# A change to a kernel

A Trainium2 kernel in Tile for eight cores. Each change is traced through the code before it is run; then its result is given, and at the end why.

## The reference

~~~python
import numpy as np
import jax
import jax.numpy as jnp
def _softmax(x, axis=-1):
    return jax.nn.softmax(x, axis=axis)
def _gelu(x):
    return jax.nn.gelu(x, approximate=True)
def _silu(x):
    return jax.nn.silu(x)
def _sigmoid(x):
    return jax.nn.sigmoid(x)
def _layernorm(x, axis=-1, eps=1e-05):
    m = jnp.mean(x, axis=axis, keepdims=True)
    v = jnp.var(x, axis=axis, keepdims=True)
    return (x - m) / jnp.sqrt(v + eps)
def _scatter_add(tgt, idx, src, axis=0):
    return tgt.at[idx].add(src)
def _segment_sum(src, seg, n):
    return jax.ops.segment_sum(src, seg, n)
kernel_name = 'mk_recurrent_d1_jaxref_r4_894da2'
def setup_float32(seed: int=0):
    np.random.seed(seed)
    _w = jnp.asarray
    def _L0_attn_setup():
        import jax, jax.numpy as jnp
        import numpy as np
        HIDDEN = 512
        KEY = 512
        EPS = 1e-05
        key = jax.random.key(0)
        k1, k2, k3 = jax.random.split(key, 3)
        B, S = (4, 512)
        x = jax.random.normal(k1, (B, S, HIDDEN), dtype=jnp.float32)
        bq = 1.0 / np.sqrt(HIDDEN)
        qkv = jax.random.uniform(k2, (HIDDEN, KEY * 3), minval=-bq, maxval=bq, dtype=jnp.float32)
        bo = 1.0 / np.sqrt(KEY)
        o_proj = jax.random.uniform(k3, (KEY, HIDDEN), minval=-bo, maxval=bo, dtype=jnp.float32)
        gamma = jnp.ones((HIDDEN,), dtype=jnp.float32)
        beta = jnp.zeros((HIDDEN,), dtype=jnp.float32)
        return {'x': x, 'qkv': qkv, 'o_proj': o_proj, 'gamma': gamma, 'beta': beta}
    _L0_attn_in = _L0_attn_setup()
    def _L0_ffn_setup():
        import jax, jax.numpy as jnp
        import numpy as np
        from jax import lax
        E = 8
        K = 2
        D = 512
        H = 352
        NS = 2
        B, T = (2, 512)
        EPS = 1e-20
        HS = H * NS
        def _silu(v):
            return v * jax.nn.sigmoid(v)
        key = jax.random.key(0)
        ks = jax.random.split(key, 8)
        s = 0.02
        return {'x': jax.random.normal(ks[0], (B, T, D), jnp.float32), 'router_w': jax.random.normal(ks[1], (E, D), jnp.float32) * 0.006, 'wg': jax.random.normal(ks[2], (E, D, H), jnp.float32) * s, 'wu': jax.random.normal(ks[3], (E, D, H), jnp.float32) * s, 'wd': jax.random.normal(ks[4], (E, H, D), jnp.float32) * s, 'sg': jax.random.normal(ks[5], (D, HS), jnp.float32) * s, 'su': jax.random.normal(ks[6], (D, HS), jnp.float32) * s, 'sd': jax.random.normal(ks[7], (HS, D), jnp.float32) * s}
    _L0_ffn_in = _L0_ffn_setup()
    _d = {'L0_attn_x': _L0_attn_in['x'], 'L0_attn_qkv': _L0_attn_in['qkv'], 'L0_attn_o_proj': _L0_attn_in['o_proj'], 'L0_attn_gamma': _L0_attn_in['gamma'], 'L0_attn_beta': _L0_attn_in['beta'], 'L0_ffn_router_w': _L0_ffn_in['router_w'], 'L0_ffn_wg': _L0_ffn_in['wg'], 'L0_ffn_wu': _L0_ffn_in['wu'], 'L0_ffn_wd': _L0_ffn_in['wd'], 'L0_ffn_sg': _L0_ffn_in['sg'], 'L0_ffn_su': _L0_ffn_in['su'], 'L0_ffn_sd': _L0_ffn_in['sd']}
    _x0 = _d['L0_attn_x']
    _d['L0_attn_x'] = jax.random.normal(jax.random.fold_in(jax.random.key(0), 1), (4, 1024, 512), dtype=_x0.dtype)
    del _x0
    return _d
def reference_float32(L0_attn_x, L0_attn_qkv, L0_attn_o_proj, L0_attn_gamma, L0_attn_beta, L0_ffn_router_w, L0_ffn_wg, L0_ffn_wu, L0_ffn_wd, L0_ffn_sg, L0_ffn_su, L0_ffn_sd):
    def _L0_attn_ref(x, qkv, o_proj, gamma, beta):
        import jax, jax.numpy as jnp
        import numpy as np
        HIDDEN = 512
        KEY = 512
        EPS = 1e-05
        residual = x
        mu = jnp.mean(x, axis=-1, keepdims=True)
        var = jnp.mean((x - mu) ** 2, axis=-1, keepdims=True)
        x_norm = (x - mu) / jnp.sqrt(var + EPS) * gamma + beta
        q = x_norm @ qkv[:, :KEY]
        k = x_norm @ qkv[:, KEY:2 * KEY]
        v = x_norm @ qkv[:, 2 * KEY:]
        scale = 1.0 / jnp.sqrt(jnp.float32(KEY))
        scores = jnp.einsum('bsk,btk->bst', q, k) * scale
        S_len = x.shape[1]
        causal = jnp.tril(jnp.ones((S_len, S_len), dtype=bool))
        scores = jnp.where(causal[None], scores, -jnp.inf)
        attn = jax.nn.softmax(scores, axis=-1)
        out = attn @ v
        out = out @ o_proj
        return out + residual
    def _L0_ffn_ref(x, router_w, wg, wu, wd, sg, su, sd):
        import jax, jax.numpy as jnp
        import numpy as np
        from jax import lax
        E = 8
        K = 2
        D = 512
        H = 352
        NS = 2
        B, T = (2, 512)
        EPS = 1e-20
        HS = H * NS
        def _silu(v):
            return v * jax.nn.sigmoid(v)
        b, t, d = x.shape
        xf = x.reshape(b * t, d)
        n = xf.shape[0]
        gates = jax.nn.softmax(xf @ router_w.T, axis=-1)
        topv, topi = lax.top_k(gates, K)
        masked = jnp.zeros_like(gates).at[jnp.arange(n)[:, None], topi].set(topv)
        masked = masked / (masked.sum(axis=-1, keepdims=True) + EPS)
        def step(acc, p):
            wg_e, wu_e, wd_e, g_e = p
            y = _silu(xf @ wg_e) * (xf @ wu_e) @ wd_e
            return (acc + y * g_e[:, None], None)
        routed, _ = lax.scan(step, jnp.zeros_like(xf), (wg, wu, wd, masked.T))
        shared = _silu(xf @ sg) * (xf @ su) @ sd
        return (routed + shared).reshape(b, t, d)
    x = L0_attn_x
    xn = _layernorm(x, axis=-1)
    s = _L0_attn_ref(xn, L0_attn_qkv, L0_attn_o_proj, L0_attn_gamma, L0_attn_beta)
    g = _silu(_L0_ffn_ref(xn, L0_ffn_router_w, L0_ffn_wg, L0_ffn_wu, L0_ffn_wd, L0_ffn_sg, L0_ffn_su, L0_ffn_sd))
    x = x + s * g
    return x
_drawn_inputs = setup_float32
def setup_float32(seed=0):
    import zlib
    import numpy as np
    out = dict(_drawn_inputs(seed))
    spreads = {'L0_attn_gamma': (1.0, 0.6), 'L0_attn_beta': (0.0, 0.8)}
    factors = {'L0_attn_qkv': 8.0,
     'L0_attn_o_proj': 8.0,
     'L0_ffn_router_w': 4.543,
     'L0_ffn_wg': 3.986,
     'L0_ffn_wu': 3.902,
     'L0_ffn_wd': 3.905}
    for name, (base, spread) in spreads.items():
        noise = np.random.default_rng([zlib.crc32(name.encode()), seed]).standard_normal(out[name].shape)
        drawn = base * np.exp(spread * noise) if base else spread * noise
        out[name] = jnp.asarray(drawn.astype(out[name].dtype))
    for name, factor in factors.items():
        out[name] = (out[name] * factor).astype(out[name].dtype)
    return out
def setup_inputs():
    return {k: jnp.asarray(v).astype(jnp.bfloat16) for k, v in setup_float32(0).items()}
def reference(**inputs):
    out = reference_float32(**{k: v.astype(jnp.float32) for k, v in inputs.items()})
    return jax.tree.map(lambda v: v.astype(jnp.bfloat16), out)
~~~

## The kernel

This version passes the check below. Parts that the changes do not touch are left out, as marked.

~~~python
import numpy as np
import concourse.bass as bass
import concourse.tile as tile
from concourse import mybir
from concourse.libnrt import (
    PhysicalAddress,
    get_dma_mask_from_physical,
    logical_to_physical_core_id,
)
from concourse.masks import make_identity
BF = mybir.dt.bfloat16
FH = mybir.dt.float16
F32 = mybir.dt.float32
I32 = mybir.dt.int32
U32 = mybir.dt.uint32
ALU = mybir.AluOpType
ACT = mybir.ActivationFunctionType
AX = mybir.AxisListType.X
PSUM = bass.MemoryType.PSUM
P = 128
D = 512
KT = 4
E = 8
H = 352
HS = 704
NJ = 4
EPS = 1e-5
NEG = -1e30
SCALE = 1.0 / float(np.sqrt(512.0))
HT = [(0, 128), (128, 128), (256, 96)]
C = 168
NS = C * E
DX = D + E
CR = C - 64
NY = (E + E // 2) * P
ST = [(i * 128, min(128, HS - i * 128)) for i in range(6)]
WB = 5
def input_shard_spec():
    return {"L0_attn_x": (("core_a", "core_b"), None, None)}
def kernel(tc, ins, outs):
# ... lines 41 to 44 left out
    sp, act, dve, pool, pe = nc.sync, nc.scalar, nc.vector, nc.gpsimd, nc.tensor
# ... lines 46 to 50 left out
    sel_tab = nc.inline_tensor(
        np.stack([np.tile(np.float32([[SCALE, 0.0, 1.0, 0.0]]), (P, 1)), np.tile(np.float32([[0.0, 1.0, 0.0, 1.0]]), (P, 1))])
# ... lines 53 to 56 left out
    xd = nc.dram_tensor("xn_rows", [NJ * P, DX], FH)
    yd = nc.dram_tensor("yd_slots", [NY + 1, D], BF)
    with (
        tc.sbuf_pool(name="const", bufs=1) as cp,
        tc.sbuf_pool(name="work", bufs=2) as wp,
        tc.tile_pool(name="ps1", bufs=8, space=PSUM) as ps1,
        tc.manual_schedule(engines={mybir.EngineType.PE, mybir.EngineType.Activation, mybir.EngineType.DVE}),
    ):
        def bank(shape, dt=F32):
            return ps1.tile(shape, dt, name="bank", tag="mm")
        fins = [cp.tile([P, D], BF, name=f"fin{j}") for j in range(NJ)]
        sg = cp.tile([P, KT, HS], BF, name="sg", tag="L0")
        su = cp.tile([P, KT, HS], BF, name="su", tag="L1")
        sd = cp.tile([P, 6, D], BF, name="sd", tag="L2")
        hS = cp.tile([P, 6, NJ * P], BF, name="hS", tag="L3")
        with tc.manual_schedule():
            wz = cp.tile([P, D], BF, name="wz")
            dve.memset(wz[:], 1.0)
            zt = cp.tile([P, DX], FH, name="zt")
            dve.memset(zt[:], 0.0)
            rw_sb = cp.tile([E, D], BF, name="rw_sb")
            act.dma_start(out=rw_sb[:], in_=ins["L0_ffn_router_w"][:, :])
            gam = cp.tile([P, KT], BF, name="gam")
            bet = cp.tile([P, KT], BF, name="bet")
            sel = cp.tile([P, 4], F32, name="sel")
            hsel = cp.tile([P, 1], F32, name="hsel")
            xv = x[0].rearrange("(j h p) d -> h p j d", j=NJ, h=2, p=P)
            x_own = [cp.tile([P, D], BF, name=f"x_own{j}") for j in range(NJ)]
            x_oth = cp.tile([P, NJ, D], BF, name="x_oth")
            wl = cp.tile([P, KT, D], BF, name="wl", tag="d4")
            wks = cp.tile([P, D], BF, name="wks")
            wos = cp.tile([P, KT, P], BF, name="wos")
            SA = 3 * P
            def load_shared(dst, name, c0, c1):
                sp.dma_start(out=dst[:, :, c0:c1], in_=ins[name][:, c0:c1].rearrange("(k p) h -> p k h", p=P))
            for j in range(NJ):
# ... lines 93 to 110 left out
            for e in range(E):
                wg.append(cp.tile([P, KT, H], BF, name="wg_", tag="wg", bufs=WB))
                wu.append(cp.tile([P, KT, H], BF, name="wu_", tag="wu", bufs=WB))
                wd.append(cp.tile([P, 3, D], BF, name="wd_", tag="wd", bufs=WB))
            def load_expert(e):
                d = sp.dma_start(out=wg[e][:], in_=ins["L0_ffn_wg"][e].rearrange("(k p) h -> p k h", p=P))
                if e == 1:
                    tc.add_manual_dep(d.ins, rows0.ins.name, mybir.DependencyInfo(mybir.DependencyClass.Sync, mybir.DependencyReason.DATA),
                                      reason="rows first")
                sp.dma_start(out=wu[e][:], in_=ins["L0_ffn_wu"][e].rearrange("(k p) h -> p k h", p=P))
                sp.dma_start(out=wd[e][:, 0:2, :], in_=ins["L0_ffn_wd"][e, 0:256, :].rearrange("(k p) h -> p k h", p=P))
                sp.dma_start(out=wd[e][0:96, 2, :], in_=ins["L0_ffn_wd"][e, 256:352, :])
            idb = cp.tile([P, P], BF, name="idb")
            make_identity(nc, idb[:])
            idh = cp.tile([P, P], FH, name="idh")
            dve.tensor_copy(idh[:], idb[:])
            mhalf = cp.tile([P, NJ], F32, name="mhalf")
            pool.memset(mhalf[:], -0.5)
            ones = cp.tile([P, P], BF, name="ones")
            pool.memset(ones[:], 1.0)
            ioe_i = cp.tile([P, E], I32, name="ioe_i")
            pool.iota(ioe_i[:], pattern=[[1, E]], base=0, channel_multiplier=0)
            rid_i = cp.tile([P, NJ], I32, name="rid_i")
            pool.iota(rid_i[:], pattern=[[P, NJ]], base=1, channel_multiplier=1)
            tri = cp.tile([P, P], BF, name="tri")
            pool.memset(tri[:], 1.0)
            pool.affine_select(out=tri[:], in_=tri[:], compare_op=ALU.is_gt, fill=0.0,
                               base=0, pattern=[[1, P]], channel_multiplier=-1)
            xs = cp.tile([P, NJ, DX], FH, name="xs")
            rid = cp.tile([P, NJ], FH, name="rid")
            pool.tensor_copy(rid[:], rid_i[:])
            iot_i = cp.tile([P, D], I32, name="iot_i", tag="a4")
            pool.iota(iot_i[:], pattern=[[1, D]], base=0, channel_multiplier=0)
            iot = cp.tile([P, D], FH, name="iot")
            pool.tensor_copy(iot[:], iot_i[:])
            ioe = cp.tile([P, E], F32, name="ioe")
            ioc = cp.tile([P, E], F32, name="ioc")
            dve.tensor_copy(ioe[:], ioe_i[:])
            dve.tensor_scalar(out=ioc[:], in0=ioe[:], scalar1=float(P), scalar2=None, op0=ALU.mult)
            iod = cp.tile([P, E], F32, name="iod")
            dve.tensor_scalar(out=iod[:], in0=ioe[:], scalar1=-64.0, scalar2=float(E * P - CR), op0=ALU.mult, op1=ALU.add)
            def transp(dst, src, ident, dt, eng):
                pt = bank([P, KT, P], dt)
                for k in range(KT):
                    pe.transpose(pt[:, k, :], src[:, k * P : (k + 1) * P], ident)
                if eng == "v":
                    dve.tensor_copy(dst, pt[:])
                else:
                    act.copy(dst, pt[:])
            def spin(n):
                pz = bank([P, D])
                for i in range(n):
                    pe.matmul(pz[:], lhsT=wz[:, 0:P], rhs=wz[:], start=True, stop=True)
            xn = xs[:, :, 0:D]
            gates = xs[:, :, D : D + E]
            rwT = cp.tile([P, KT, E], BF, name="rwT")
# ... lines 167 to 171 left out
            xrT = cp.tile([P, KT, NJ * P], BF, name="xrT", tag="a4")
# ... lines 173 to 182 left out
            sumw = cp.tile([P, E], F32, name="sumw")
            act.copy(sumw[:], plg[:, NJ, :])
            mv = cp.tile([P, 2, NJ, 2], F32, name="mv")
            ve = cp.tile([P, NJ], F32, name="ve")
            r1 = cp.tile([P, NJ], F32, name="r1")
            ve2 = cp.tile([P, 2, NJ], F32, name="ve2")
            rr = cp.tile([P, 2, NJ], F32, name="rr")
            nb = cp.tile([P, 2, NJ], F32, name="nb")
            def stats(w, j, src):
                st = wp.tile([P, 6], F32, name="st", bufs=4)
                dve.bn_stats(st[:], src)
                dve.bn_aggr(mv[:, w, j, :], st[:])
            def norm1(h):
                s2 = slice(2 * h, 2 * h + 2)
                dve.tensor_scalar(out=ve[:, s2], in0=mv[:, 0, s2, 1], scalar1=EPS, scalar2=None, op0=ALU.add)
                pool.tensor_tensor(out=r1[:, s2], in0=ve[:, s2], in1=mhalf[:, 0:2], op=ALU.pow)
            def xnorm(j):
                dve.tensor_scalar(out=xn[:, j, :], in0=x_own[j][:], scalar1=mv[:, 0, j, 0:1], scalar2=r1[:, j : j + 1],
                                  op0=ALU.subtract, op1=ALU.mult)
            def norm2(w):
                pool.tensor_scalar(out=ve2[:, w], in0=mv[:, w, :, 1], scalar1=1.0 + EPS, scalar2=EPS * EPS, op0=ALU.mult, op1=ALU.add)
                pool.tensor_tensor(out=rr[:, w], in0=ve2[:, w], in1=mhalf[:], op=ALU.pow)
# ... lines 205 to 213 left out
            xnT = cp.tile([P, KT, NJ * P], FH, name="xnT", tag="b4")
            def xn_t(j):
                transp(xnT[:, :, j * P : (j + 1) * P], xn[:, j, :], idh[:], FH, "s")
            wlT = cp.tile([P, KT, D], BF, name="wlT", tag="c4")
            def wl_t(t):
                transp(wlT[:, :, t * P : (t + 1) * P], wl[:, t, :], idb[:], BF, "s")
# ... lines 220 to 223 left out
            SH = [P, NJ, E]
            lg = cp.tile(SH, F32, name="lg")
            lg2 = cp.tile(SH, F32, name="lg2")
            nmr = cp.tile([P, NJ], F32, name="nmr")
# ... lines 228 to 233 left out
            top = cp.tile([P, NJ, 8], F32, name="top")
            idx = cp.tile([P, NJ, 8], U32, name="idx")
# ... lines 236 to 239 left out
            ev = cp.tile(SH, F32, name="ev")
            ex = cp.tile(SH, F32, name="ex")
            dve.tensor_tensor(out=ev[:], in0=lg[:], in1=top[:, :, 0:1].broadcast_to(SH), op=ALU.subtract)
            idf = cp.tile([P, 2, NJ], F32, name="idf")
            dve.tensor_copy(idf[:].rearrange("p s j -> p j s"), idx[:, :, 0:2])
            oh = cp.tile([P, 2, NJ, E], F32, name="oh")
# ... lines 246 to 249 left out
            mm_ = cp.tile(SH, BF, name="mm_")
            dve.tensor_tensor(out=mm_[:], in0=oh[:, 0], in1=oh[:, 1], op=ALU.add)
            def up_half(w, i, g=None, c=None):
                o, n = ST[i]
                g = bank([P, D]) if g is None else g
                c = c or slice(0, D)
                for k in range(KT):
                    pe.matmul(g[0:n, c], lhsT=w[:, k, o : o + n], rhs=xnT[:, k, c], start=(k == 0), stop=(k == KT - 1))
                return g
            def up_act(i, g):
                n = ST[i][1]
                sl = wp.tile([P, D], BF, name="sl")
                act.activation(sl[0:n, :], g[0:n, :], ACT.Silu)
                return sl
            def up_mul(i, sl, u):
                n = ST[i][1]
                dve.tensor_tensor(out=hS[0:n, i, :], in0=sl[0:n, :], in1=u[0:n, :], op=ALU.mult)
            def shared_up(i):
                g = up_half(sg, i)
                sl = up_act(i, g)
                up_mul(i, sl, up_half(su, i))
# ... lines 271 to 290 left out
            sgu = cp.tile([P, KT, P], BF, name="sgu")
            ssum = cp.tile([P, NJ], F32, name="ssum")
            den = cp.tile([P, NJ], F32, name="den")
            ovf = cp.tile(SH, F32, name="ovf")
            sf = cp.tile([P, 2, NJ], F32, name="sf")
            slotg = cp.tile([P, 2, NJ], I32, name="slotg")
            exm = cp.tile(SH, F32, name="exm")
            dve.tensor_tensor(out=exm[:], in0=ex[:], in1=mm_[:], op=ALU.mult)
            dve.tensor_reduce(out=ssum[:], in_=ex[:], axis=AX, op=ALU.add)
            rk = cp.tile(SH, F32, name="rk")
# ... lines 301 to 315 left out
            cmx = cp.tile([P, 1], F32, name="cmx")
            flag = cp.tile([P, 1], I32, name="flag")
            for j in range(NJ):
                pe.matmul(pcn[:], lhsT=ones[:], rhs=mm_[:, j, :], start=(j == 0), stop=(j == NJ - 1))
            sp.dma_start(out=xd.ap().rearrange("(j p) d -> p j d", p=P), in_=xs[:])
            load_expert(0)
            oneh = [cp.tile([P, E // 2, NJ, C], FH, name="oneh", tag="xhT")]
            pidx = [bank([P, E + E // 2])]
            idxs = cp.tile([P, E + E // 2], I32, name="idxs")
            xm = [cp.tile([P, DX], FH, name=f"xm{e}") for e in range(E)]
            xr = [cp.tile([P, DX], FH, name=f"xr{q}") for q in range(E // 2)]
            def onehot(e):
                for j in range(NJ):
                    dve.tensor_scalar(out=oneh[e // 4][:, e % 4, j, :], in0=iot[:, 0:C], scalar1=rk[:, j, e : e + 1], scalar2=None, op0=ALU.is_equal)
            def slot_rows(q):
                for e in (2 * q, 2 * q + 1):
                    for j in range(NJ):
                        pe.matmul(pidx[-1][:, e : e + 1], lhsT=oneh[e // 4][:, e % 4, j, 0:P], rhs=rid[:, j : j + 1], start=(j == 0), stop=(j == NJ - 1))
                for b in range(2):
                    h = slice(64 * b, 64 * b + 64)
                    for j in range(NJ):
                        pe.matmul(pidx[-1][h, E + q : E + q + 1], lhsT=oneh[q // 2][:, 2 * (q % 2) + b, j, CR:C], rhs=rid[:, j : j + 1],
                                  start=(j == 0), stop=(j == NJ - 1))
            def slot_index(q0, q1):
                for c in (slice(2 * q0, 2 * q1), slice(E + q0, E + q1)):
                    dve.tensor_scalar(out=idxs[:, c], in0=pidx[-1][:, c], scalar1=-1.0, scalar2=0.0, op0=ALU.add, op1=ALU.max)
            last_load = [None]
            def load_xe(q):
                for dst, c in ((xm[2 * q], 2 * q), (xm[2 * q + 1], 2 * q + 1), (xr[q], E + q)):
                    last_load[0] = pool.indirect_dma_start(
                        out=dst[:], out_offset=None, in_=xd.ap(),
                        in_offset=bass.IndirectOffsetOnAxis(ap=idxs[:, c : c + 1], axis=0),
                        bounds_check=NJ * P - 1)
# ... lines 349 to 356 left out
            mask = cp.tile([P, 2 * P], BF, name="mask")
# ... lines 358 to 360 left out
            def xhat(w, j):
                if w == 0 or j % 2 == 0:
                    src = x_own[j][:] if w == 0 else x_oth[:, j, :]
                    act.activation(xh[:, 2 * j + w, :], src, ACT.Identity, scale=rr[:, w, j : j + 1], bias=nb[:, w, j : j + 1])
                else:
                    pool.tensor_scalar(out=xh[:, 2 * j + 1, :], in0=x_oth[:, j, :], scalar1=mv[:, 1, j, 0:1], scalar2=rr[:, 1, j : j + 1],
                                       op0=ALU.subtract, op1=ALU.mult)
# ... lines 368 to 370 left out
            gamf = cp.tile([P, KT], F32, name="gamf")
            betf = cp.tile([P, KT], F32, name="betf")
            fac = cp.tile([P, KT], F32, name="fac")
            mrg = cp.tile([P, KT, P], BF, name="mrg")
            mine = cp.tile([P, KT + 1, P], FH, name="mine")
            wvo = cp.tile([P, KT, P], FH, name="wvo")
            brep = cp.tile([P, KT, P], FH, name="brep")
            every = cp.tile([P, 8, KT + 1, P], FH, name="every")
# ... lines 379 to 382 left out
            slot_index(0, 2)
            load_xe(0)
            rows0 = last_load[0]
            load_xe(1)
            wl_t(3)
            shared_up(3)
            pk = bank([P, KT, P], BF)
            for k in range(KT):
                pe.transpose(pk[:, k, :], wks[:, k * P : (k + 1) * P], idb[:])
# ... lines 392 to 394 left out
            xh = cp.tile([P, 2 * NJ, D], FH, name="xh", tag="xh")
# ... lines 396 to 399 left out
            sl5 = wp.tile([P, D], BF, name="sl")
# ... lines 401 to 412 left out
            oneh.append(cp.tile([P, E // 2, NJ, C], FH, name="onehb"))
            dve.tensor_scalar(out=mask[:, P:], in0=mask[:, P:], scalar1=hsel[:], scalar2=None, op0=ALU.add)
            acc = cp.tile([P, NJ, D], BF, name="acc")
            def shared_down(j):
                py = bank([P, D])
                for i, (_, n) in enumerate(ST):
                    o = P - n
                    pe.matmul(py[:], lhsT=hS[o:P, i, j * P : (j + 1) * P], rhs=sd[o:P, i, :],
                              start=(i == 0), stop=(i == len(ST) - 1))
                act.activation(acc[:, j, :], py[:], ACT.Copy, scale=0.5)
# ... lines 423 to 441 left out
        fw = cp.tile([P, KT, HS], BF, name="fw", tag="L0")
        fd = cp.tile([P, 6, D], BF, name="fd", tag="L2")
        fh = cp.tile([P, 6, D], BF, name="fh", tag="L3")
        ctr = cp.tile([P, 1], F32, name="ctr")
        gse = cp.tile([P, NJ, E], F32, name="gse")
        gcol = cp.tile([P, NJ], F32, name="gcol")
        over = nc.values_load(flag[0:1, 0:1], min_val=0, max_val=1)
        with tc.If(over != 0):
# ... lines 450 to 452 left out
            with tc.For_i(0, E, 1) as ei:
# ... lines 454 to 462 left out
                for i, (o, n) in enumerate(HT):
# ... lines 464 to 467 left out
                    sl = wp.tile([P, D], BF, name="sl")
                    act.activation(sl[0:n, :], g[0:n, :], ACT.Silu)
                    dve.tensor_tensor(out=fh[0:n, i, :], in0=sl[0:n, :], in1=u[0:n, :], op=ALU.mult)
                for j in range(NJ):
# ... lines 472 to 475 left out
                    dve.scalar_tensor_tensor(out=acc[:, j, :], in0=py[:], scalar=gcol[:, j : j + 1], in1=acc[:, j, :],
                                             op0=ALU.mult, op1=ALU.add)
        with tc.manual_schedule():
            gm = [cp.tile([P, 1], F32, name=f"gm{e}") for e in range(E)]
            gr = [cp.tile([P, 1], F32, name=f"gr{q}") for q in range(E // 2)]
            xeT = [cp.tile([P, KT, 2, C], FH, name="xeT", tag="xeT", bufs=3) for q in range(E // 2)]
            for e in range(1, WB):
                load_expert(e)
            land = [cp.tile([P, 7, D], BF, name=f"land{j}", tag=f"L{j}") for j in range(NJ)]
            def xpose(e):
                transp(xeT[e // 2][:, :, e % 2, 0:P], xm[e], idh[:], FH, "s" if e % 2 else "v")
                dve.tensor_copy(gm[e][:], xm[e][:, D + e : D + e + 1])
            def xposer(q):
                pt = bank([P, KT, P], FH)
                for k in range(KT):
                    pe.transpose(pt[:, k, :], xr[q][:, k * P : (k + 1) * P], idh[:])
                dve.tensor_copy(xeT[q][:, :, :, P:C], pt[:].rearrange("p k (b s) -> p k b s", b=2)[:, :, :, P - CR :])
                for b in range(2):
                    h = slice(64 * b, 64 * b + 64)
                    dve.tensor_copy(gr[q][h, :], xr[q][h, D + 2 * q + b : D + 2 * q + b + 1])
            hTs = {}
            def expert_up(e):
                hT = hTs[e] = wp.tile([P, 3, C], BF, name="hT", bufs=4)
                for i, (o, n) in enumerate(HT):
                    gu = bank([P, 2, C])
                    for s, w in ((0, wg[e]), (1, wu[e])):
                        for k in range(KT):
                            pe.matmul(gu[0:n, s, :], lhsT=w[:, k, o : o + n], rhs=xeT[e // 2][:, k, e % 2, :],
                                      start=(k == 0), stop=(k == KT - 1))
                    sl = wp.tile([P, C], BF, name="sle")
                    act.activation(sl[0:n, :], gu[0:n, 0, :], ACT.Silu)
                    dve.tensor_tensor(out=hT[0:n, i, :], in0=sl[0:n, :], in1=gu[0:n, 1, :], op=ALU.mult)
            def evac(out, py, g, eng):
                if eng == "v":
                    dve.tensor_scalar(out=out, in0=py, scalar1=g, scalar2=None, op0=ALU.mult)
                else:
                    act.activation(out, py, ACT.Copy, scale=g)
            yr = {}
            def down_main(e):
                rows = yd.ap()[e * P : (e + 1) * P, :]
                if e < E - 1:
                    py = bank([P, D])
                    for i, (o, n) in enumerate(HT):
                        pe.matmul(py[:], lhsT=hTs[e][0:n, i, 0:P], rhs=wd[e][0:n, i, :], start=(i == 0), stop=(i == 2))
                    y = wp.tile([P, D], BF, name="ym")
                    evac(y[:], py[:], gm[e][:], "s" if e % 2 else "v")
                    pool.dma_start(out=rows, in_=y[:])
                    return
                for c, eng in ((slice(0, D // 2), "v"), (slice(D // 2, D), "s")):
                    py = bank([P, D // 2])
                    for i, (o, n) in enumerate(HT):
                        pe.matmul(py[:], lhsT=hTs[e][0:n, i, 0:P], rhs=wd[e][0:n, i, c], start=(i == 0), stop=(i == 2))
                    y = cp.tile([P, D // 2], BF, name="yl" + eng)
                    evac(y[:], py[:], gm[e][:], eng)
                    sp.dma_start(out=rows[:, c], in_=y[:])
            def down_rest(q):
                py = bank([P, D])
                for i, (o, n) in enumerate(HT):
                    for b in range(2):
                        pe.matmul(py[64 * b : 64 * b + 64, :], lhsT=hTs[2 * q + b][0:n, i, CR:C], rhs=wd[2 * q + b][0:n, i, :],
                                  start=(i == 0), stop=(i == 2))
                yr[q] = wp.tile([P, D], BF, name="yr")
                evac(yr[q][:], py[:], gr[q][:], "v")
                pool.dma_start(out=yd.ap()[(E + q) * P : (E + q + 1) * P, :], in_=yr[q][:])
            xhT = cp.tile([P, KT, 2 * NJ * P], FH, name="xhT", tag="xhT")
            xg = cp.tile([P, KT, NJ * P], FH, name="xg", tag="c4")
            q2 = cp.tile([P, KT, NJ * P], FH, name="q2", tag="e4")
            xb = cp.tile([P, NJ, D], FH, name="xb", tag="d4")
            A = [dict() for _ in range(NJ)]
            def xhat_t(t):
                transp(xhT[:, :, t * P : (t + 1) * P], xh[:, t, :], idh[:], FH, "v" if t % 4 >= 2 else "s")
            def queries(k):
                xho = xhT[:].rearrange("p k (j s q) -> p k j s q", s=2, q=P)
                dve.tensor_scalar(out=xg[:, k, :].rearrange("p (j q) -> p j q", q=P), in0=xho[:, k, :, 0, :],
                                  scalar1=gamf[:, k : k + 1], scalar2=betf[:, k : k + 1], op0=ALU.mult, op1=ALU.add)
            def q2proj(t):
                pq = bank([P, D])
                for k in range(KT):
                    pe.matmul(pq[:], lhsT=every[:, 2 * t, k, :], rhs=xg[:, k, :],
                              start=(k == 0), stop=(k == KT - 1))
                if t % 2:
                    act.activation(q2[:, t, :], pq[:], ACT.Copy, scale=gamf[:, t : t + 1])
                else:
                    dve.tensor_scalar(out=q2[:, t, :], in0=pq[:], scalar1=gamf[:, t : t + 1], scalar2=None, op0=ALU.mult)
            def residual(j):
                dve.tensor_tensor(out=xb[:, j, :].rearrange("p (r c) -> p r c", r=4), in0=xn[:, j, :].rearrange("p (r c) -> p r c", r=4),
                                  in1=every[:, 1::2, KT, :], op=ALU.add)
            def scores(j, i=None):
                W = 256 * (j + 1)
# ... lines 565 to 576 left out
            def smax(j, half=None):
                a = A[j]
                if not half:
                    a["nm"] = wp.tile([P, 2], F32, name="nm")
                for i, (sc, c0, n) in enumerate(a["sc"]):
                    if half is not None and i != half:
                        continue
                    dve.tensor_reduce(out=a["nm"][:, i : i + 1], in_=sc[:, 0:n], axis=AX, op=ALU.max, negate=True)
                if len(a["sc"]) == 2 and half != 0:
                    dve.tensor_tensor(out=a["nm"][:, 0:1], in0=a["nm"][:, 0:1], in1=a["nm"][:, 1:2], op=ALU.min)
            def sexp(j, half=None):
                a = A[j]
                if not half:
                    a["l"] = wp.tile([P, 2], F32, name="l", bufs=4)
                    a["pr"] = wp.tile([P, 8 * P], FH, name="pr")
                for i, (sc, c0, n) in enumerate(a["sc"]):
                    if half is not None and i != half:
                        continue
                    act.activation(a["pr"][:, c0 : c0 + n], sc[:, 0:n], ACT.Exp, bias=a["nm"][:, 0:1], accum_out=a["l"][:, i : i + 1])
            def snorm(j):
                l = A[j]["l"]
                if len(A[j]["sc"]) == 2:
                    dve.tensor_tensor(out=l[:, 0:1], in0=l[:, 0:1], in1=l[:, 1:2], op=ALU.add)
                dve.reciprocal(l[:, 0:1], l[:, 0:1])
            def ptrans(j):
                a = A[j]
                a["pT"] = bank([P, 8 * P], FH)
                for t in range(2 * (j + 1)):
                    pe.transpose(a["pT"][:, t * P : (t + 1) * P], a["pr"][:, t * P : (t + 1) * P], idh[:])
            def pcopy(j, on_dve=False):
                a = A[j]
                W = 256 * (j + 1)
                a["pTs"] = wp.tile([P, 8 * P], FH, name="pTs")
                (dve.tensor_copy if on_dve else act.copy)(a["pTs"][:, 0:W], a["pT"][:, 0:W])
            def context(j, ks=range(KT)):
                a = A[j]
                nk = 2 * (j + 1)
                a["pc"] = bank([P, KT, P])
                for k in ks:
                    for t in range(nk):
                        pe.matmul(a["pc"][:, k, :], lhsT=xh[:, t, k * P : (k + 1) * P], rhs=a["pTs"][:, t * P : (t + 1) * P],
                                  start=(t == 0), stop=(t == nk - 1))
            def ccopy(j, ks=slice(0, KT)):
                a = A[j]
                n = ks.stop - ks.start
                c = wp.tile([P, n, P], FH, name=f"ctx{n}")
                act.copy(c[:], a["pc"][:, ks])
                a.setdefault("ctx", []).extend(c[:, i, :] for i in range(n))
            def oproj(j):
                a = A[j]
                a["po"] = bank([P, D])
                for k in range(KT):
                    pe.matmul(a["po"][:], lhsT=a["ctx"][k], rhs=every[:, 1::2, k, :], start=(k == 0), stop=(k == KT - 1))
            def oadd(j):
                dve.scalar_tensor_tensor(out=xb[:, j, :], in0=A[j]["po"][:], scalar=A[j]["l"][:, 0:1], in1=xb[:, j, :],
                                         op0=ALU.mult, op1=ALU.add)
            gy = [cp.tile([P, D], BF, name=f"gy{j}") for j in range(2)]
            def gather(j, s):
                if j < 2 and s:
                    pool.indirect_dma_start(
                        out=gy[j][:], out_offset=None, in_=yd.ap(),
                        in_offset=bass.IndirectOffsetOnAxis(ap=slotg[:, s, j : j + 1], axis=0), bounds_check=NY)
                    return
                pool.indirect_dma_start(
                    out=acc[:, j, :], out_offset=None, in_=yd.ap(),
                    in_offset=bass.IndirectOffsetOnAxis(ap=slotg[:, s, j : j + 1], axis=0),
                    bounds_check=NY, compute_op=ALU.add)
            def gadd(j):
                dve.tensor_tensor(out=acc[:, j, :], in0=acc[:, j, :], in1=gy[j][:], op=ALU.add)
            def silu(j):
                A[j]["gg"] = wp.tile([P, D], FH, name="gg")
                act.activation(A[j]["gg"][:], acc[:, j, :], ACT.Silu, scale=2.0)
            def tanh(j):
                A[j]["th"] = wp.tile([P, D], FH, name="th")
                act.activation(A[j]["th"][:], acc[:, j, :], ACT.Tanh)
            def tmul(j):
                dve.tensor_tensor(out=xb[:, j, :], in0=xb[:, j, :], in1=acc[:, j, :], op=ALU.mult)
            def tfinal(j):
                g = wp.tile([P, D], FH, name="gg")
                dve.scalar_tensor_tensor(out=g[:], in0=A[j]["th"][:], scalar=1.0, in1=xb[:, j, :], op0=ALU.add, op1=ALU.mult)
                dve.tensor_tensor(out=fins[j][:], in0=g[:], in1=x_own[j][:], op=ALU.add)
            def prefinal(j):
                dve.tensor_tensor(out=xb[:, j, :], in0=xb[:, j, :], in1=A[j]["gg"][:], op=ALU.mult)
                dve.tensor_tensor(out=xb[:, j, :], in0=xb[:, j, :], in1=x_own[j][:], op=ALU.add)
            def sfinal(j):
                gg = A[j]["gg"]
                dve.scalar_tensor_tensor(out=gg[:], in0=A[j]["po"][:], scalar=A[j]["l"][:, 0:1], in1=gg[:], op0=ALU.mult, op1=ALU.mult)
                dve.tensor_tensor(out=fins[j][:], in0=gg[:], in1=xb[:, j, :], op=ALU.add)
            def silu_table():
                act.activation(idxs[:, 0:1].bitcast(F32), zt[:, 0:1], ACT.Silu)
            xpose(0)
            xpose(1)
            xposer(0)
# ... lines 670 to 682 left out
            pidx.append(bank([P, E + E // 2]))
            slot_rows(2)
            slot_rows(3)
            slot_index(2, 4)
            load_xe(2)
            load_xe(3)
            down_main(0)
            load_expert(5)
            xpose(2)
            xpose(3)
            xposer(1)
# ... lines 694 to 706 left out
            xpose(4)
            xpose(5)
            xposer(2)
# ... lines 710 to 720 left out
            xpose(6)
            xpose(7)
            xposer(3)
# ... lines 724 to 826 left out
~~~

## The check

Each version is built for the chip and then run in the instruction-level simulator with its race detector on. The run must end, and the outputs must be finite and agree with the reference within bounds. A version can fail by a data race, a semaphore race, a deadlock, NaN or inf, wrong values, a read of memory that it has not written, or a refusal by the build. The simulator fills memory that was never written with NaN and refuses most reads of bytes that still belong to an earlier tile. Tile gives a tile its slot at its first write; tiles of one tag take their slots in the order in which the code first writes them, while other ready work may be reordered; a deadlock over slots is found when the kernel is built.

## Change 1, to the kernel above

~~~diff
--- before.py
+++ after.py
@@ -13,6 +13,7 @@
 F32 = mybir.dt.float32
 I32 = mybir.dt.int32
 U32 = mybir.dt.uint32
+U16 = mybir.dt.uint16
 ALU = mybir.AluOpType
 ACT = mybir.ActivationFunctionType
 AX = mybir.AxisListType.X
@@ -30,7 +31,8 @@
 HT = [(0, 128), (128, 128), (256, 96)]
 C = 168
 NS = C * E
-DX = D + E
+NT = 4 * P
+CS = (C - P + 15) // 16
 CR = C - 64
 NY = (E + E // 2) * P
 ST = [(i * 128, min(128, HS - i * 128)) for i in range(6)]
@@ -54,7 +56,6 @@
     hsel_tab = nc.inline_tensor(
         np.stack([np.full((P, 1), NEG, np.float32), np.zeros((P, 1), np.float32)])
     )
-    xd = nc.dram_tensor("xn_rows", [NJ * P, DX], FH)
     yd = nc.dram_tensor("yd_slots", [NY + 1, D], BF)
     with (
         tc.sbuf_pool(name="const", bufs=1) as cp,
@@ -72,7 +73,7 @@
         with tc.manual_schedule():
             wz = cp.tile([P, D], BF, name="wz")
             dve.memset(wz[:], 1.0)
-            zt = cp.tile([P, DX], FH, name="zt")
+            zt = cp.tile([P, D], FH, name="zt")
             dve.memset(zt[:], 0.0)
             rw_sb = cp.tile([E, D], BF, name="rw_sb")
             act.dma_start(out=rw_sb[:], in_=ins["L0_ffn_router_w"][:, :])
@@ -113,10 +114,7 @@
                 wu.append(cp.tile([P, KT, H], BF, name="wu_", tag="wu", bufs=WB))
                 wd.append(cp.tile([P, 3, D], BF, name="wd_", tag="wd", bufs=WB))
             def load_expert(e):
-                d = sp.dma_start(out=wg[e][:], in_=ins["L0_ffn_wg"][e].rearrange("(k p) h -> p k h", p=P))
-                if e == 1:
-                    tc.add_manual_dep(d.ins, rows0.ins.name, mybir.DependencyInfo(mybir.DependencyClass.Sync, mybir.DependencyReason.DATA),
-                                      reason="rows first")
+                sp.dma_start(out=wg[e][:], in_=ins["L0_ffn_wg"][e].rearrange("(k p) h -> p k h", p=P))
                 sp.dma_start(out=wu[e][:], in_=ins["L0_ffn_wu"][e].rearrange("(k p) h -> p k h", p=P))
                 sp.dma_start(out=wd[e][:, 0:2, :], in_=ins["L0_ffn_wd"][e, 0:256, :].rearrange("(k p) h -> p k h", p=P))
                 sp.dma_start(out=wd[e][0:96, 2, :], in_=ins["L0_ffn_wd"][e, 256:352, :])
@@ -131,14 +129,19 @@
             ioe_i = cp.tile([P, E], I32, name="ioe_i")
             pool.iota(ioe_i[:], pattern=[[1, E]], base=0, channel_multiplier=0)
             rid_i = cp.tile([P, NJ], I32, name="rid_i")
-            pool.iota(rid_i[:], pattern=[[P, NJ]], base=1, channel_multiplier=1)
+            pool.iota(rid_i[:], pattern=[[-P, NJ]], base=NT, channel_multiplier=-1)
+            am_i = cp.tile([P, 2, P], I32, name="am_i")
+            am = cp.tile([P, 2, P], FH, name="am")
+            for i, c in enumerate((0, CR)):
+                pool.iota(am_i[:, i, :], pattern=[[1, P]], base=2 * P - c, channel_multiplier=-1)
+            dve.tensor_scalar(out=am_i[:], in0=am_i[:], scalar1=15, scalar2=None, op0=ALU.bitwise_and)
+            dve.tensor_scalar(out=am[:], in0=am_i[:], scalar1=0.0, scalar2=None, op0=ALU.is_equal)
             tri = cp.tile([P, P], BF, name="tri")
             pool.memset(tri[:], 1.0)
             pool.affine_select(out=tri[:], in_=tri[:], compare_op=ALU.is_gt, fill=0.0,
                                base=0, pattern=[[1, P]], channel_multiplier=-1)
-            xs = cp.tile([P, NJ, DX], FH, name="xs")
-            rid = cp.tile([P, NJ], FH, name="rid")
-            pool.tensor_copy(rid[:], rid_i[:])
+            gw = cp.tile([P, NJ, E + 2], FH, name="gw")
+            pool.tensor_copy(gw[:, :, E], rid_i[:])
             iot_i = cp.tile([P, D], I32, name="iot_i", tag="a4")
             pool.iota(iot_i[:], pattern=[[1, D]], base=0, channel_multiplier=0)
             iot = cp.tile([P, D], FH, name="iot")
@@ -161,8 +164,8 @@
                 pz = bank([P, D])
                 for i in range(n):
                     pe.matmul(pz[:], lhsT=wz[:, 0:P], rhs=wz[:], start=True, stop=True)
-            xn = xs[:, :, 0:D]
-            gates = xs[:, :, D : D + E]
+            xn = cp.tile([P, NJ, D], FH, name="xn")
+            gates = gw[:, :, 0:E]
             rwT = cp.tile([P, KT, E], BF, name="rwT")
             spin(6)
             pw = bank([P, KT, E], BF)
@@ -211,7 +214,17 @@
             stats(0, 3, x_own[3][:])
             norm1(1)
             norm2(0)
-            xnT = cp.tile([P, KT, NJ * P], FH, name="xnT", tag="b4")
+            xt4 = cp.tile([P, NT + 1, KT], FH, name="xt4", tag="b4")
+            pool.memset(xt4[:, NT : NT + 1, :], 0.0)
+            xnT = xt4[:, 0:NT, :].rearrange("p t k -> p k t")
+            bm = cp.tile([P, 8], FH, name="bm")
+            br = cp.tile([P, 2, CS], FH, name="br")
+            for t, pat, o in ((bm, [[16, 8]], 0), (br, [[64, 2], [16, CS]], P - CR)):
+                pool.memset(t[:], 1.0)
+                pool.affine_select(out=t[:], in_=t[:], compare_op=ALU.is_ge, fill=0.0,
+                                   base=-o, pattern=[[-a, n] for a, n in pat], channel_multiplier=1)
+                pool.affine_select(out=t[:], in_=t[:], compare_op=ALU.is_ge, fill=0.0,
+                                   base=15 + o, pattern=pat, channel_multiplier=-1)
             def xn_t(j):
                 transp(xnT[:, :, j * P : (j + 1) * P], xn[:, j, :], idh[:], FH, "s")
             wlT = cp.tile([P, KT, D], BF, name="wlT", tag="c4")
@@ -317,35 +330,47 @@
             flag = cp.tile([P, 1], I32, name="flag")
             for j in range(NJ):
                 pe.matmul(pcn[:], lhsT=ones[:], rhs=mm_[:, j, :], start=(j == 0), stop=(j == NJ - 1))
-            sp.dma_start(out=xd.ap().rearrange("(j p) d -> p j d", p=P), in_=xs[:])
             load_expert(0)
             oneh = [cp.tile([P, E // 2, NJ, C], FH, name="oneh", tag="xhT")]
-            pidx = [bank([P, E + E // 2])]
-            idxs = cp.tile([P, E + E // 2], I32, name="idxs")
-            xm = [cp.tile([P, DX], FH, name=f"xm{e}") for e in range(E)]
-            xr = [cp.tile([P, DX], FH, name=f"xr{q}") for q in range(E // 2)]
+            pidx = [bank([P, E + E // 2, 2])]
+            gsl = cp.tile([P, E + E // 2], F32, name="gsl")
+            ix = cp.tile([P, E, 12], U16, name="ix")
+            xeT = [cp.tile([P, C, KT], FH, name="xeT", tag="xeT", bufs=E) for e in range(E)]
             def onehot(e):
                 for j in range(NJ):
                     dve.tensor_scalar(out=oneh[e // 4][:, e % 4, j, :], in0=iot[:, 0:C], scalar1=rk[:, j, e : e + 1], scalar2=None, op0=ALU.is_equal)
             def slot_rows(q):
+                def rg(e, j):
+                    return gw[:, j, e : E + 1 : E - e]
                 for e in (2 * q, 2 * q + 1):
                     for j in range(NJ):
-                        pe.matmul(pidx[-1][:, e : e + 1], lhsT=oneh[e // 4][:, e % 4, j, 0:P], rhs=rid[:, j : j + 1], start=(j == 0), stop=(j == NJ - 1))
+                        pe.matmul(pidx[-1][:, e, :], lhsT=oneh[e // 4][:, e % 4, j, 0:P], rhs=rg(e, j), start=(j == 0), stop=(j == NJ - 1))
                 for b in range(2):
                     h = slice(64 * b, 64 * b + 64)
                     for j in range(NJ):
-                        pe.matmul(pidx[-1][h, E + q : E + q + 1], lhsT=oneh[q // 2][:, 2 * (q % 2) + b, j, CR:C], rhs=rid[:, j : j + 1],
+                        pe.matmul(pidx[-1][h, E + q, :], lhsT=oneh[q // 2][:, 2 * (q % 2) + b, j, CR:C], rhs=rg(2 * q + b, j),
                                   start=(j == 0), stop=(j == NJ - 1))
-            def slot_index(q0, q1):
+            tms = {}
+            def slot_spread(q0, q1):
+                n, p = q1 - q0, pidx[-1]
+                tm = wp.tile([P, 2 * n, 8], FH, name="tm")
+                tr = wp.tile([P, n, 2, CS], FH, name="tr")
+                dve.tensor_tensor(out=tm[:], in0=bm[:].unsqueeze(1).broadcast_to([P, 2 * n, 8]),
+                                  in1=p[:, 2 * q0 : 2 * q1, 0:1].broadcast_to([P, 2 * n, 8]), op=ALU.mult)
+                for q in range(q0, q1):
+                    dve.tensor_tensor(out=tr[:, q - q0], in0=br[:], in1=p[:, E + q, 0:1].unsqueeze(1).broadcast_to([P, 2, CS]), op=ALU.mult)
+                tms[q0] = tm, tr
+            def slot_lists(q0, q1):
+                n = q1 - q0
+                tm, tr = tms[q0]
+                pw = bank([P, 2 * n, 8 + CS])
+                pe.matmul(pw[:, :, 0:8], lhsT=am[:, 0, :], rhs=tm[:], start=True, stop=True)
+                pe.matmul(pw[:, :, 8:], lhsT=am[:, 1, :], rhs=tr[:].rearrange("p q b s -> p (q b) s"), start=True, stop=True)
+                dve.tensor_scalar(out=ix[:, 2 * q0 : 2 * q1, 0 : 8 + CS], in0=pw[:], scalar1=-float(KT), scalar2=float(KT * NT), op0=ALU.mult, op1=ALU.add)
                 for c in (slice(2 * q0, 2 * q1), slice(E + q0, E + q1)):
-                    dve.tensor_scalar(out=idxs[:, c], in0=pidx[-1][:, c], scalar1=-1.0, scalar2=0.0, op0=ALU.add, op1=ALU.max)
-            last_load = [None]
-            def load_xe(q):
-                for dst, c in ((xm[2 * q], 2 * q), (xm[2 * q + 1], 2 * q + 1), (xr[q], E + q)):
-                    last_load[0] = pool.indirect_dma_start(
-                        out=dst[:], out_offset=None, in_=xd.ap(),
-                        in_offset=bass.IndirectOffsetOnAxis(ap=idxs[:, c : c + 1], axis=0),
-                        bounds_check=NJ * P - 1)
+                    dve.tensor_copy(gsl[:, c], pidx[-1][:, c, 1])
+            def load_xe(e):
+                pool.indirect_copy(xeT[e][:], xt4[:], ix[:, e, 0 : 8 + CS], True)
             onehot(0)
             onehot(1)
             up_mul(0, sl0, u0)
@@ -380,11 +405,11 @@
             shared_up(2)
             slot_rows(0)
             slot_rows(1)
-            slot_index(0, 2)
-            load_xe(0)
-            rows0 = last_load[0]
-            load_xe(1)
+            slot_spread(0, 2)
             wl_t(3)
+            slot_lists(0, 2)
+            for e in range(4):
+                load_xe(e)
             shared_up(3)
             pk = bank([P, KT, P], BF)
             for k in range(KT):
@@ -476,23 +501,9 @@
                     dve.scalar_tensor_tensor(out=acc[:, j, :], in0=py[:], scalar=gcol[:, j : j + 1], in1=acc[:, j, :],
                                              op0=ALU.mult, op1=ALU.add)
         with tc.manual_schedule():
-            gm = [cp.tile([P, 1], F32, name=f"gm{e}") for e in range(E)]
-            gr = [cp.tile([P, 1], F32, name=f"gr{q}") for q in range(E // 2)]
-            xeT = [cp.tile([P, KT, 2, C], FH, name="xeT", tag="xeT", bufs=3) for q in range(E // 2)]
             for e in range(1, WB):
                 load_expert(e)
             land = [cp.tile([P, 7, D], BF, name=f"land{j}", tag=f"L{j}") for j in range(NJ)]
-            def xpose(e):
-                transp(xeT[e // 2][:, :, e % 2, 0:P], xm[e], idh[:], FH, "s" if e % 2 else "v")
-                dve.tensor_copy(gm[e][:], xm[e][:, D + e : D + e + 1])
-            def xposer(q):
-                pt = bank([P, KT, P], FH)
-                for k in range(KT):
-                    pe.transpose(pt[:, k, :], xr[q][:, k * P : (k + 1) * P], idh[:])
-                dve.tensor_copy(xeT[q][:, :, :, P:C], pt[:].rearrange("p k (b s) -> p k b s", b=2)[:, :, :, P - CR :])
-                for b in range(2):
-                    h = slice(64 * b, 64 * b + 64)
-                    dve.tensor_copy(gr[q][h, :], xr[q][h, D + 2 * q + b : D + 2 * q + b + 1])
             hTs = {}
             def expert_up(e):
                 hT = hTs[e] = wp.tile([P, 3, C], BF, name="hT", bufs=4)
@@ -500,7 +511,7 @@
                     gu = bank([P, 2, C])
                     for s, w in ((0, wg[e]), (1, wu[e])):
                         for k in range(KT):
-                            pe.matmul(gu[0:n, s, :], lhsT=w[:, k, o : o + n], rhs=xeT[e // 2][:, k, e % 2, :],
+                            pe.matmul(gu[0:n, s, :], lhsT=w[:, k, o : o + n], rhs=xeT[e][:, :, k],
                                       start=(k == 0), stop=(k == KT - 1))
                     sl = wp.tile([P, C], BF, name="sle")
                     act.activation(sl[0:n, :], gu[0:n, 0, :], ACT.Silu)
@@ -518,7 +529,7 @@
                     for i, (o, n) in enumerate(HT):
                         pe.matmul(py[:], lhsT=hTs[e][0:n, i, 0:P], rhs=wd[e][0:n, i, :], start=(i == 0), stop=(i == 2))
                     y = wp.tile([P, D], BF, name="ym")
-                    evac(y[:], py[:], gm[e][:], "s" if e % 2 else "v")
+                    evac(y[:], py[:], gsl[:, e : e + 1], "s" if e % 2 else "v")
                     pool.dma_start(out=rows, in_=y[:])
                     return
                 for c, eng in ((slice(0, D // 2), "v"), (slice(D // 2, D), "s")):
@@ -526,7 +537,7 @@
                     for i, (o, n) in enumerate(HT):
                         pe.matmul(py[:], lhsT=hTs[e][0:n, i, 0:P], rhs=wd[e][0:n, i, c], start=(i == 0), stop=(i == 2))
                     y = cp.tile([P, D // 2], BF, name="yl" + eng)
-                    evac(y[:], py[:], gm[e][:], eng)
+                    evac(y[:], py[:], gsl[:, e : e + 1], eng)
                     sp.dma_start(out=rows[:, c], in_=y[:])
             def down_rest(q):
                 py = bank([P, D])
@@ -535,7 +546,7 @@
                         pe.matmul(py[64 * b : 64 * b + 64, :], lhsT=hTs[2 * q + b][0:n, i, CR:C], rhs=wd[2 * q + b][0:n, i, :],
                                   start=(i == 0), stop=(i == 2))
                 yr[q] = wp.tile([P, D], BF, name="yr")
-                evac(yr[q][:], py[:], gr[q][:], "v")
+                evac(yr[q][:], py[:], gsl[:, E + q : E + q + 1], "v")
                 pool.dma_start(out=yd.ap()[(E + q) * P : (E + q + 1) * P, :], in_=yr[q][:])
             xhT = cp.tile([P, KT, 2 * NJ * P], FH, name="xhT", tag="xhT")
             xg = cp.tile([P, KT, NJ * P], FH, name="xg", tag="c4")
@@ -662,11 +673,9 @@
                 gg = A[j]["gg"]
                 dve.scalar_tensor_tensor(out=gg[:], in0=A[j]["po"][:], scalar=A[j]["l"][:, 0:1], in1=gg[:], op0=ALU.mult, op1=ALU.mult)
                 dve.tensor_tensor(out=fins[j][:], in0=gg[:], in1=xb[:, j, :], op=ALU.add)
+            scr = cp.tile([P, 1], F32, name="scr")
             def silu_table():
-                act.activation(idxs[:, 0:1].bitcast(F32), zt[:, 0:1], ACT.Silu)
-            xpose(0)
-            xpose(1)
-            xposer(0)
+                act.activation(scr[:], zt[:, 0:1], ACT.Silu)
             xhat_t(0)
             xhat_t(2)
             xhat(1, 1)
@@ -680,17 +689,15 @@
             expert_up(1)
             xhat(1, 0)
             xhat(1, 2)
-            pidx.append(bank([P, E + E // 2]))
+            pidx.append(bank([P, E + E // 2, 2]))
             slot_rows(2)
             slot_rows(3)
-            slot_index(2, 4)
-            load_xe(2)
-            load_xe(3)
+            slot_spread(2, 4)
             down_main(0)
+            slot_lists(2, 4)
+            for e in range(4, E):
+                load_xe(e)
             load_expert(5)
-            xpose(2)
-            xpose(3)
-            xposer(1)
             down_main(1)
             for t in (1, 5, 3, 7):
                 xhat_t(t)
@@ -704,9 +711,6 @@
             expert_up(3)
             down_main(2)
             load_expert(7)
-            xpose(4)
-            xpose(5)
-            xposer(2)
             q2proj(2)
             down_main(3)
             down_rest(1)
@@ -718,9 +722,6 @@
             down_main(4)
             residual(2)
             residual(3)
-            xpose(6)
-            xpose(7)
-            xposer(3)
             down_main(5)
             down_rest(2)
             expert_up(6)
~~~

### Trace

1. The diff, in order.
 - `U16`, `NT = 512`, `CS = (40+15)//16 = 3`; `DX`, the DRAM rows `xd` and the dependency "rows first" go.
 - `rid_i` now runs down from 512; masks `am_i` and `am` [P,2,P] are new.
 - `xs` and `rid` become `xn` [P,4,512] and `gw` [P,4,10]: gates in columns 0:8, `rid_i` in column 8.
 - `xnT` becomes a view of `xt4` [P,513,4], tag b4; masks `bm` and `br` are new.
 - `pidx` becomes [P,12,2]; `gsl`, `ix` [P,8,12] U16 and eight `xeT` [P,168,4] are new.
 - `slot_index` and the row loads become `slot_spread`, `slot_lists` and `indirect_copy`.
 - `xpose` and `xposer` go; expert inputs and gate scalars are renamed; `scr` replaces `idxs` as scratch.

2. Row numbers. `pattern=[[-P, NJ]], base=NT, channel_multiplier=-1` gives 512-128j-p, that is 512 minus token t. At j=0, p=0 it is 512; at j=3, p=127 it is 1. All fit fp16 exactly and none is zero, so zero can mark an empty slot. With `scalar1=-float(KT), scalar2=float(KT * NT)` a value 512-t maps to 4t, and 0 maps to 2048, the zeroed row `xt4[:, NT : NT + 1, :]`. The intended scheme is consistent.

3. Main spread masks. `bm` keeps 16s <= p <= 16s+15. `am[:,0]` is one where (256+m-p) & 15 is 0, so m is congruent to p mod 16. `pw[m,s]` then picks exactly one p = 16s + m%16, and every group of 16 partitions gets the same list. One term per sum, as wanted.

4. Rest masks. Offset 24: slot 128 of half b sits at p = 64b+24. `am[:,1]` has base 152, so m is congruent to p+8, the same as p-24 mod 16. Does `br` with b=0, s=2 overreach? It covers p 56..71, and 64..71 belong to the other half. Those eight fill list positions 168..175, past the 168 outputs of `xeT[e]`. Positions 128..167 are clean; the overreach is harmless.

5. Which column holds which quantity? `rg` returns `gw[:, j, e : E + 1 : E - e]`. For e=0: start 0, stop 9, step 8, giving 0 and 8. For e=3: 3 and 8. For e=7: step 1, giving 7 and 8. Always two elements, with the gate first and the row number second.
 The matmul into `pidx[-1][:, e, :]` keeps that order: element 0 is the slot's gate, element 1 its 512-t.

6. The readers. `slot_spread` uses `p[:, 2 * q0 : 2 * q1, 0:1]` and `p[:, E + q, 0:1]`, which are the gates. `slot_lists` runs `dve.tensor_copy(gsl[:, c], pidx[-1][:, c, 1])`, which are the row numbers. Is the order reversed anywhere between? `gates = gw[:, :, 0:E]` and `pool.tensor_copy(gw[:, :, E], rid_i[:])` fix the columns; neither the matmul nor `tms` permutes them. The two are exchanged.

7. What follows from the exchange. For a gate of 0.6 the index is 4*(512-0.6) = 2045.6, cast to about 2046; gate 0 gives 2048. With gates in 0..1 every index lies in 2044..2048, and four elements end at 2052 = 513*4. No access leaves `xt4`, so the copy reads written bytes: the tail of token 511 and the zero row. Every occupied expert slot computes on nearly the same input, and `evac` scales it by 1..512 instead of a gate.

8. Size of the result. Expert weights have spread about 0.08. With a quarter to half of a row nonzero, h is about 0.9 to 1.3 and y about 0.6 to 1.5. Multiplied by a row number whose rms is near 295, the routed sum reaches hundreds, and the silu with `scale=2.0` reaches 500 to 1200. BF16 `acc` and fp16 `gg` hold that.
 Attention: `qkv` and `o_proj` entries have spread 8/22.6/1.73 = 0.20; normed rows times gamma plus beta have rms about 1.6; v is about 7.6 and, as the scores are large and the softmax peaked, the projected output is about 35.
 `sfinal` writes po*l*gg into `gg`, FH; `tmul` writes xb*acc into `xb`, FH. A product of spreads 35 and 500 to 1200 is 17,000 to 42,000, so among two million elements per pair of cores many pass 65,504. An fp16 conversion without saturation gives inf there, and `fins` carries it on. The Trainium skill does not say whether the write saturates; if it does, the values are merely wrong.

9. PSUM in the new helpers. `slot_spread` has one PSUM input per instruction, allowed on VectorE. In `pw` two matmuls with start write disjoint columns of one bank in turn; the second clears the written bits, not data, as the Trainium skill's "PSUM — Partial Sum Buffer" states, and neither accumulates further. `pw` is 4*11*4 = 176 bytes per partition, inside a bank. `pidx` covers both 64-partition halves before they are read.

10. Lifetimes. `xt4` is read by `load_xe(4..7)` later than before; no printed tile of tag b4 follows. `oneh[1]` is unchanged. Tags tm and tr have two buffers and two calls. `ix` is written on 0:11 and read on 0:11.

11. Space. `xeT` goes from 3*2688 to 8*1344 bytes, growth 2,688; the eight `xm` and four `xr` (12,480 bytes) go. The total falls. The removed manual dependency ordered only a load against the row fetch that is gone.

12. GpSimd neighbours. `indirect_copy` reads SBUF `ix`, written by VectorE, and `xt4`, written by ScalarE and the memset; those are tile accesses that get semaphores. GpSimd touches no PSUM here.

13. Weighing. The exchange of gate and row number is certain on every schedule, and no printed line offends a memory or ordering rule before it. Row numbers as gates swell the expert terms by hundreds, so fp16 products should overflow to inf before the comparison of values; plainly finite wrong values come second, should the writes saturate or the sizes be smaller than estimated.

Verdict before the run: it produces NaN or inf (chance of passing: 3 in 100).

### Result

The version produced NaN or inf.

~~~text
concourse.bass_interp.WorkerFailure: Worker process crashed during simulation: 1 (exit code 1), 2 (exit code 1), 3 (exit code 1), 4 (exit code 1), 5 (exit code 1), 6 (exit code 1), 7 (exit code 1), 8 (exit code 1)
Worker 1 raised bass_rust.NonfiniteError: xb_837 has 417 nonfinite elements, 0.63629150390625%
(The other workers' errors are in this exception's `raised`, and on stderr.)
~~~

## Trying a fix

Steps 5 to 8 found it: gates index the copies, row numbers scale the expert outputs. Worker 1's message puts the non-finite values in `xb_837`: 417, or 0.636 percent, of 65,536, one [128, 512] block. Reversing the three reads repairs both half-tables and leaves `rg`'s positive step alone.

~~~diff
--- before.py
+++ after.py
@@ -357,7 +357,7 @@
                 tr = wp.tile([P, n, 2, CS], FH, name="tr")
                 dve.tensor_tensor(out=tm[:], in0=bm[:].unsqueeze(1).broadcast_to([P, 2 * n, 8]),
-                                  in1=p[:, 2 * q0 : 2 * q1, 0:1].broadcast_to([P, 2 * n, 8]), op=ALU.mult)
+                                  in1=p[:, 2 * q0 : 2 * q1, 1:2].broadcast_to([P, 2 * n, 8]), op=ALU.mult)
                 for q in range(q0, q1):
-                    dve.tensor_tensor(out=tr[:, q - q0], in0=br[:], in1=p[:, E + q, 0:1].unsqueeze(1).broadcast_to([P, 2, CS]), op=ALU.mult)
+                    dve.tensor_tensor(out=tr[:, q - q0], in0=br[:], in1=p[:, E + q, 1:2].unsqueeze(1).broadcast_to([P, 2, CS]), op=ALU.mult)
                 tms[q0] = tm, tr
             def slot_lists(q0, q1):
@@ -369,5 +369,5 @@
                 dve.tensor_scalar(out=ix[:, 2 * q0 : 2 * q1, 0 : 8 + CS], in0=pw[:], scalar1=-float(KT), scalar2=float(KT * NT), op0=ALU.mult, op1=ALU.add)
                 for c in (slice(2 * q0, 2 * q1), slice(E + q0, E + q1)):
-                    dve.tensor_copy(gsl[:, c], pidx[-1][:, c, 1])
+                    dve.tensor_copy(gsl[:, c], pidx[-1][:, c, 0])
             def load_xe(e):
                 pool.indirect_copy(xeT[e][:], xt4[:], ix[:, e, 0 : 8 + CS], True)
~~~

Occupied slots now give 4t and empty slots 2048, so every four-element read stays within the 2,052 elements of `xt4`; `gsl` holds gates of at most 1. Shapes, space and ordering are unchanged. The remaining risk is a fault that the wrong values hid: a list order or a wrong offset in the rest masks would now show as wrong values. The counts of steps 2 to 4 speak against it. Chance of passing: 88 in 100.

The patched version passed the check.

The pass confirms that the exchanged reads alone made the version fail the check, and that the list order and rest masks, which the forecast left open, give right values. The three reads were tested only together, and the patched version was not run on a chip. The patch cures the fault and gives up nothing. Row numbers in `gw` column 0, gates in 1 to 8 and a positive-step slice in `rg` would serve too.

## Why change 1 failed

The rule that decides the case is in the code: a reader's column must match the order in which `rg` slices `gw`. Its step `E - e` is positive and the gate's column lies below column `E`, so the gate always comes first.

Before the change the two quantities never shared a result. `pidx` held row numbers only, and each gate travelled inside the fetched row, to be taken from column `D + e`.

On a chip the same code would fetch wrong rows and apply wrong weights, so the output would be wrong there too (not run).

The trace in hindsight. The forecast was right, by the real cause. Steps 5 and 6 decided it. Step 8 has two false numbers. "two million elements per pair of cores": one pair handles 1024*512 = 524,288; two million is all eight cores. "A product of spreads 35 and 500 to 1200" was applied to `tmul` as well, but `acc` is half of what `silu` sees with `scale=2.0`, so there 250 to 600, or 8,750 to 21,000. Its "quarter to half of a row nonzero" was a guess, as the gate lines are left out. Step 7's "nearly the same input" is too strong: the indices 2044 to 2048 that it allows for gates in 0..1 start five different windows, each one feature group further on than the one before, from the whole of token 511 down to zeros alone. The lines that fill `gates` are left out, so how many of the five occur cannot be read here. The result settles the doubt about saturation for the simulator: the values became nonfinite, and in `xb`. The patched version bears out steps 2 to 4, whose masks and row numbers it uses unchanged.

To carry over. When a change packs two quantities into one matmul's output columns, work out the element order of the strided slice that feeds it, and match each reader's column to it by name.
